# A change to a kernel

A Trainium2 kernel in raw Bass. Each change is traced through the code before it is run; then its result is given, and at the end why.

## The inputs

From the reference program:

~~~python
kernel_name = 'mk_conv_seq_d2_conv_nchw256_95fe4f'
~~~

The reference program's inputs, by name, type and shape:

~~~text
x: float32 [4, 256, 64, 64]
L0_conv_Wq: float32 [32, 256]
L0_conv_bq: float32 [32]
L0_conv_Wk: float32 [32, 256]
L0_conv_bk: float32 [32]
L0_conv_Wv: float32 [256, 256]
L0_conv_bv: float32 [256]
L0_conv_gamma: float32 [1]
L1_conv_theta_w: float32 [32, 256]
L1_conv_theta_b: float32 [32]
L1_conv_phi_w: float32 [32, 256]
L1_conv_phi_b: float32 [32]
L1_conv_g_w: float32 [128, 256]
L1_conv_g_b: float32 [128]
L1_conv_out_w: float32 [256, 128]
L1_conv_out_b: float32 [256]
L1_conv_gamma: float32 [1]
~~~

## The kernel

This version passes the check below.

~~~python
from collections import namedtuple
from contextlib import ExitStack
import concourse.bass as bass
from concourse import mybir
B, C, N = 4, 256, 4096
P = 128
DK = C // 8
DV = C // 2
CT = C // P
R3 = 3 * DK
CH = 512
NCH = N // CH
SUBS = CH // P
IMG_W = 64
PW = IMG_W // 2
KT = (N // P, N // 4 // P)
KC = (N // CH, N // 4 // CH)
VT = (CT, 1)
WCOLS = 2 * P + C + DV
W_KQ, W_V, W_G = (0, P), 2 * P, 2 * P + C
COL_KQ, COL_BV, COL_BG, COL_BO, COL_G0, COL_G1 = (0, 1), 2, 4, 5, 7, 8
NCOLS = 9
PHASE = NCH * KT[0], NCH * KT[1]
IMAGE = sum(PHASE)
TILES = B * IMAGE
RING = 4
SRING = 3
AHEAD, SPLIT_AHEAD, SUM_AHEAD = 3, 2, 2
QSLOTS = 12
ASLOTS, PSLOTS = 4, 2
X0, X1, Y, S0, S1, S2, O0, A = range(8)
Job = namedtuple("Job", "name l b c k")
Entry = namedtuple("Entry", "place job")
def tile_no(l, b, n, t=0):
    return b * IMAGE + l * PHASE[0] + n * KT[l] + t
def tile_at(g):
    b, r = divmod(g, IMAGE)
    l = int(r >= PHASE[0])
    n, t = divmod(r - l * PHASE[0], KT[l])
    return l, b, n, t
def chunk_no(l, b, n):
    return (2 * b + l) * NCH + n
def chunk_before(l, b, n):
    k = chunk_no(l, b, n) - 1
    return (k // NCH % 2, k // (2 * NCH), k % NCH) if k >= 0 else None
def wide(l, b, n):
    return l == 0 and n < NCH - 1
def gated(l, b):
    return l == 1 or b == 0
def begin_step(h, ahead):
    l, b, _, _ = tile_at(h)
    return max(h - ahead, tile_no(l, b, 0) if gated(l, b) else 0)
def begun_at(g, ahead):
    return [h for h in range(g, min(g + ahead + 1, TILES)) if begin_step(h, ahead) == g]
def make_plan():
    before, during, bank = {}, {}, {}
    def on(job, at):
        bank[job] = at
        return job
    def maxima(l, b, n, kc, sub, at):
        return on(Job("ST", l, b, n, kc * SUBS + sub), at)
    def project0(b, c, banks):
        k, v0, v1 = banks
        return (on(Job("K0", 0, b, c, 0), k), Job("K0L", 0, b, c, 0),
                on(Job("V0", 0, b, c, 0), v0), Job("V0L", 0, b, c, 0),
                on(Job("V0", 0, b, c, 1), v1), Job("V0L", 0, b, c, 1))
    def rounding(l, b, c):
        return [Job("X", l, b, c, 0)] + [Job("XL", l, b, c, k) for k in range(CT)]
    def put(g, place, *jobs):
        for job in jobs:
            during.setdefault(g, []).append(Entry(place, job))
    turn = [X1, Y, S0, S1, S2]
    st_turn = [X0, O0, A]
    begin = [*rounding(0, 0, 0), *rounding(0, 0, 1)]
    for c in range(NCH):
        k, kl, v0, vl0, v1, vl1 = project0(0, c, [turn[(3 * c + i) % len(turn)] for i in range(3)])
        st = [maxima(0, 0, 0, c - 1, s, st_turn[(4 * c + s) % 3]) for s in range(SUBS)] if c else []
        begin += st[:2] + [k, v0, kl] + st[2:] + [vl0, v1, vl1]
        if c + 2 < NCH:
            begin += rounding(0, 0, c + 2)
    begin += [maxima(0, 0, 0, NCH - 1, s, (X0, O0, A, X1)[s]) for s in range(SUBS)]
    begin.append(on(Job("M", 0, 0, 0, 0), X0))
    before[0] = begin
    for b in range(B):
        more = b + 1 < B
        for n in range(NCH):
            g = tile_no(0, b, n)
            prev = chunk_before(0, b, n)
            if prev is not None:
                if wide(*prev):
                    for k in range(SUBS):
                        put(g + 1 + k, 1, Job("R", *prev, k))
                    put(g + 1 + SUBS, 1, Job("D2", *prev, 0))
                else:
                    put(g, 1, on(Job("D2", *prev, 0), X1))
                if prev[0] == 0:
                    c, h = prev[2], g + 1 + SUBS
                    put(h + 1, 1, Job("N", *prev, 0))
                    put(h + 3, 1, Job("N", *prev, 1))
                    put(h + 5, 1, Job("X", 1, b, c, 0))
                    put(h + 6, 1, Job("XL", 1, b, c, 0))
                    put(h + 8, 1, Job("XL", 1, b, c, 1))
                    put(h + 10, 1, on(Job("K1", 1, b, c, 0), X1))
                    put(h + 11, 1, Job("K1K", 1, b, c, 0), Job("K1Q", 1, b, c, 0))
                    put(h + 12, 1, Job("K1M", 1, b, c, 0), Job("K1L", 1, b, c, 0))
                    put(h + 13, 3, on(Job("G1", 1, b, c, 0), X1))
                    put(h + 15, 1, on(Job("T1", 1, b, c, 0), X1))
                    put(h + 16, 1, Job("T1L", 1, b, c, 0))
                else:
                    for k in range(CT):
                        put(g + 3 + 2 * k, 1, on(Job("Z", *prev, k), X1))
                        put(g + 3 + 1 + 2 * k, 1, Job("ZA", *prev, k))
            put(g + 22, 1, Job("XB", 0, b, n, 0))
            if n + 1 < NCH:
                steps = sorted(([(t, 3 if t else 1, X0) for t in range(25)]
                         + [(t, 1, X1) for t in (8, 11, 14, 22, 23, 24, 25)]), key=lambda e: e[:2])
                for i, (t, place, at) in enumerate(steps):
                    put(g + t, place, maxima(0, b, n + 1, i // SUBS, i % SUBS, at))
                put(g + 27, 1, Job("M", 0, b, n + 1, 0))
            else:
                for i, (t, place, at) in enumerate([(t, 3, X0) for t in range(28)]):
                    put(g + t, place, maxima(1, b, i // SUBS, 0, i % SUBS, at))
                if more:
                    for c in range(2):
                        put(g + 20 + 5 * c, 1, Job("X", 0, b + 1, c, 0))
                        put(g + 21 + 5 * c, 1, Job("XL", 0, b + 1, c, 0))
                        put(g + 23 + 5 * c, 1, Job("XL", 0, b + 1, c, 1))
            if wide(0, b, n):
                put(g + KT[0] - SUM_AHEAD, 3, Job("PL", 0, b, n, 0))
            if wide(0, b, n):
                put(g + KT[0], 1, on(Job("D1", 0, b, n, 0), X1))
            else:
                put(g + KT[0] - 1, 2, on(Job("D1", 0, b, n, 0), X1))
        last, c = (0, b, NCH - 1), NCH - 1
        d2 = on(Job("D2", *last, 0), X0)
        k1, g1 = on(Job("K1", 1, b, c, 0), X0), on(Job("G1", 1, b, c, 0), S0)
        t1 = on(Job("T1", 1, b, c, 0), S0)
        st = [maxima(1, b, 0, 1, s, (X1, Y, S1, S2)[s]) for s in range(SUBS)]
        m0 = on(Job("M", 1, b, 0, 0), X1)
        add = [Job("N", *last, k) for k in range(CT)]
        rnd = rounding(1, b, c)
        k1k, k1q, k1m, k1l = (Job(name, 1, b, c, 0) for name in ("K1K", "K1Q", "K1M", "K1L"))
        t1l = Job("T1L", 1, b, c, 0)
        if more:
            k0, k0l, v00, v00l, v01, v01l = project0(b + 1, 0, (S1, Y, S0))
            k1_, k1_l, v10, v10l, v11, v11l = project0(b + 1, 1, (S2, X1, S1))
            k2, k2l, v20, v20l, v21, v21l = project0(b + 1, 2, (O0, Y, X1))
            before[tile_no(1, b, 0)] = [
                d2, k0, v00, *add, v01, *rnd, k0l, v00l, v01l, k1_, v10, k1_l, v10l, v11, v11l,
                k1, *rounding(0, b + 1, 2), k1k, g1, k1m, t1, *rounding(0, b + 1, 3), *st, k2, v20, m0,
                k1q, k1l, t1l, k2l, v20l]
        else:
            before[tile_no(1, b, 0)] = [d2, *add, *rnd, k1, k1k, g1, k1m, t1, *st, m0, k1q, k1l, t1l]
        for n in range(NCH):
            g = tile_no(1, b, n)
            if n:
                prev = (1, b, n - 1)
                put(g, 1, on(Job("D2", *prev, 0), X0))
                for k in range(CT):
                    put(g + 2 + 2 * k, 3, on(Job("Z", *prev, k), X0))
                    put(g + 2 + 1 + 2 * k, 3, Job("ZA", *prev, k))
                if n + 1 < NCH:
                    put(g, 1, Job("M", 1, b, n + 1, 0))
                if n in (4, 5):
                    for i in range(2):
                        put(g + 5 + i, 1, maxima(1, b, NCH - 1, 0, 2 * (n - 4) + i, X1))
            else:
                for s in range(SUBS):
                    put(g + s, 3, maxima(1, b, 1, 1, s, X0))
                put(g + 5, 1, Job("M", 1, b, 1, 0))
            put(g + KT[1] - 1, 2, on(Job("D1", 1, b, n, 0), X0))
            if n + 2 < NCH:
                for s, (t, place) in enumerate(((4, 3), (5, 3), (6, 3), (7, 3))):
                    put(g + t, place, maxima(1, b, n + 2, 1, s, Y))
            if more:
                if n < NCH - 1:
                    for s, (t, place, at) in enumerate(((2, 3, Y), (3, 3, Y), (5, 3, X0), (6, 3, X0))):
                        put(g + t, place, maxima(0, b + 1, 0, n, s, at))
                if n == NCH - 2:
                    for s in range(SUBS):
                        put(g + 4 + s, 3, maxima(0, b + 1, 0, NCH - 1, s, Y))
                if n == NCH - 1:
                    put(g, 1, Job("M", 0, b + 1, 0, 0))
        if more:
            g = tile_no(1, b, 0)
            put(g, 1, v21)
            put(g + 1, 1, v21l)
            k_at = {3: 2, 4: 8 + 3, 5: 16 + 4, 6: 32 + 1, 7: 40 + 1}
            v_at = {3: (5, 8), 4: (8 + 6, 16 + 1), 5: (24, 24 + 3),
                    6: (PHASE[1] + 8, PHASE[1] + 11), 7: (PHASE[1] + 14, PHASE[1] + 17)}
            for c in range(3, NCH):
                k, kl, v0, vl0, v1, vl1 = project0(b + 1, c, (X1, X1, X1))
                put(g + k_at[c], 3, k)
                put(g + k_at[c] + 2, 1, kl)
                put(g + v_at[c][0], 3, v0)
                put(g + v_at[c][0] + 2, 1, vl0)
                put(g + v_at[c][1], 3, v1)
                put(g + v_at[c][1] + 2, 1, vl1)
            for c, t in ((4, 4), (5, 8 + 4), (6, 16 + 5), (7, 24 + 6)):
                put(g + t, 1, Job("X", 0, b + 1, c, 0))
                put(g + t, 3, Job("XL", 0, b + 1, c, 0))
                put(g + t + 2, 1, Job("XL", 0, b + 1, c, 1))
    tail = (1, B - 1, NCH - 1)
    end = [on(Job("D2", *tail, 0), X0)]
    end += [on(Job("Z", *tail, k), (X0, X1)[k]) for k in range(CT)] + [Job("ZA", *tail, k) for k in range(CT)]
    for entries in during.values():
        entries.sort(key=lambda e: e.place)
    return before, during, end, bank
BEFORE, DURING, END, BANK = make_plan()
def job_order():
    for g in range(TILES):
        for job in BEFORE.get(g, ()):
            yield job
        for entry in DURING.get(g, ()):
            yield entry.job
    for job in END:
        yield job
USE, USES = {}, [0] * 8
ROUND, HIGH = {}, {}
LAST_READ = []
ROW_OF = {}
for _job in job_order():
    if _job in BANK:
        USE[_job] = USES[BANK[_job]]
        USES[BANK[_job]] += 1
    if _job.name == "X":
        ROUND[_job] = len(ROUND)
        LAST_READ.append(Job("G1", 1, _job.b, _job.c, 0) if _job.l else Job("V0", 0, _job.b, _job.c, 1))
    if _job.name in ("M", "D2") and _job not in BANK and not (_job.name == "D2" and wide(*_job[1:4])):
        ROW_OF[_job] = sum(j.name == _job.name for j in ROW_OF)
    if _job.name in ("K0", "V0", "K1Q", "K1K", "T1"):
        HIGH[_job] = len(HIGH)
LAST_MAX, LAST_ON_Y, LAST_ON = {}, {}, {}
for _job in job_order():
    if _job.name == "ST":
        LAST_MAX[_job[1:4]] = _job
    if BANK.get(_job) == Y:
        LAST_ON_Y[_job.b + 1 if _job.l else _job.b] = _job
for _g, _jobs in BEFORE.items():
    for _job in _jobs:
        if _job in BANK and BANK[_job] >= S0:
            LAST_ON[_g, BANK[_job]] = _job
def build(nc, x_d, w_d, wo_d, cols_d, y_d):
    f32, f32r = mybir.dt.float32, mybir.dt.float32r
    ALU, ACT, AX = mybir.AluOpType, mybir.ActivationFunctionType, mybir.AxisListType
    x_v = x_d.rearrange("b (t p) n -> p (b t) n", p=P)
    y_v = y_d.rearrange("b (t p) n -> p (b t) n", p=P)
    w_v = w_d.rearrange("(t p) m -> p t m", p=P)
    spill_v = nc.dram_tensor("spill", [B, C, N], f32, kind="Internal").ap().rearrange("b (t p) n -> p (b t) n", p=P)
    ctx = ExitStack()
    with ctx:
        def sb(name, shape, dt=f32):
            return ctx.enter_context(nc.sbuf_tensor(name, shape, dt))
        def pb(name):
            return ctx.enter_context(nc.psum_tensor(name, [P, CH], f32))
        def sem(name):
            return ctx.enter_context(nc.semaphore(name))
        xa = [sb(f"xa{i}", [P, CT, CH]) for i in range(ASLOTS)]
        xp = [sb(f"xp{i}", [P, CT, CH]) for i in range(PSLOTS)]
        keys = (sb("keys0", [P, KT[0] * P], f32r), sb("keys1", [P, KT[1] * P], f32r))
        queries = sb("queries", [P, QSLOTS, CH], f32r)
        vh = (sb("vh0", [P, KT[0], C], f32r), sb("vh1", [P, KT[1], DV], f32r))
        vl = (sb("vl0", [P, KT[0], C], f32r), sb("vl1", [P, KT[1], DV], f32r))
        prob = sb("prob", [P, RING, CH])
        prob_h = sb("prob_h", [P, RING, CH], f32r)
        prob_l = sb("prob_l", [P, RING, CH], f32r)
        xh = [sb(f"xh{i}", [P, CT, CH], f32r) for i in range(2)]
        xl = [sb(f"xl{i}", [P, CT, CH], f32r) for i in range(2)]
        w_sb = prob[:, :, :].rearrange("p i c -> p (i c)")[:, 0:CT * WCOLS].rearrange("p (t m) -> p t m", t=CT)
        wh = sb("wh", [P, CT, WCOLS], f32r)
        wl = sb("wl", [P, CT, WCOLS], f32r)
        wo = sb("wo", [DV, C])
        cols = sb("cols", [P, NCOLS])
        gbv = sb("gbv", [P, CT])
        cb = sb("cb", [P, CT])
        ident = sb("ident", [P, P])
        ident_r = sb("ident_r", [P, P], f32r)
        ones = sb("ones", [P, 1])
        mx0 = sb("mx0", [P, SUBS, KC[0]])
        mx1 = sb("mx1", [P, NCH, SUBS, KC[1]])
        nm_wide = sb("nm_wide", [P, SUBS, R3 + 2], f32r)
        nm_cols, nm_turned = sb("nm_cols", [P, DK], f32r), sb("nm_turned", [P, DK])
        psums, psums_l = sb("psums", [P, CH], f32r), sb("psums_l", [P, CH], f32r)
        ones_r = sb("ones_r", [P, P], f32r)
        rsum = sb("rsum", [P, SUBS])
        osb = sb("osb", [P, CT, CH])
        zc = sb("zc", [P, CT, CH])
        gpool = sb("gpool", [P, P])
        ppool = sb("ppool", [2 * DK, P])
        s_ps = [pb(f"s_ps{i}") for i in range(SRING)]
        o_ps = [pb(f"o_ps{i}") for i in range(2)]
        acc = pb("acc")
        aux = (pb("aux0"), pb("aux1"), o_ps[1], *s_ps, o_ps[0], acc)
        w_in, cols_in = sem("w_in"), sem("cols_in")
        xa_in = [sem(f"xa_in{i}") for i in range(ASLOTS)]
        xa_out = [sem(f"xa_out{i}") for i in range(ASLOTS)]
        xp_in = [sem(f"xp_in{i}") for i in range(PSLOTS)]
        pool_setup, dve_setup, act_setup, pe_setup = (
            sem("pool_setup"), sem("dve_setup"), sem("act_setup"), sem("pe_setup"))
        s_full, p_ready, ph_ready, pl_ready = sem("s_full"), sem("p_ready"), sem("ph_ready"), sem("pl_ready")
        av_done, acc_done = sem("av_done"), sem("acc_done")
        full = [sem(f"full{i}") for i in range(len(aux))]
        free = [sem(f"free{i}") for i in range(len(aux))]
        xh_ready, xl_ready, high_ready = sem("xh_ready"), sem("xl_ready"), sem("high_ready")
        xb_ready, x1_ready, y_ready = sem("xb_ready"), sem("x1_ready"), sem("y_ready")
        ppool_ready, key1_ready = sem("ppool_ready"), sem("key1_ready")
        mx_chain, rsum_ready, normed = sem("mx_chain"), sem("rsum_ready"), sem("normed")
        nm_turn, nm_in = sem("nm_turn"), sem("nm_in")
        low_sums, inverted = sem("low_sums"), sem("inverted")
        psums_ready, o_act, o_dve = sem("psums_ready"), sem("o_act"), sem("o_dve")
        def chunk(n):
            return slice(n * CH, (n + 1) * CH)
        def q_slot(l, b, n):
            return chunk_no(l, b, n) % QSLOTS
        def image0(b, n):
            return b * NCH + n
        def a_slot(l, b, n):
            k = chunk_no(l, b, n)
            return k % ASLOTS, k // ASLOTS
        def x_of(b, c):
            p = image0(b, c)
            if p < ASLOTS:
                return xa[p], xa_in[p], 16
            p -= ASLOTS
            return xp[p % PSLOTS], xp_in[p % PSLOTS], 16 * (p // PSLOTS + 1)
        def wait(eng, sem_, value):
            if value > 0:
                eng.wait_ge(sem_, value)
        def wait_full(eng, job):
            eng.wait_ge(full[BANK[job]], USE[job] + 1)
        def wait_free(eng, job):
            eng.wait_ge(free[BANK[job]], USE[job] + 1)
        def wait_scaled(eng, l, b, c):
            wait_free(eng, Job("D1" if wide(l, b, c) else "D2", l, b, c, 0))
        KQ_K, KQ_Q, NM = slice(0, 2 * DK), slice(2 * DK, R3), slice(R3, R3 + 2)
        Q_PAD = slice(2 * DK, P)
        K1, LK, LQ = slice(0, DK), slice(2 * DK, R3), slice(DK, 2 * DK)
        block = ctx.enter_context(nc.Block())
        @block.sync
        def _(sp):
            def load_p(p):
                b, c = divmod(p, NCH)
                dst, loaded, _ = x_of(b, c)
                sp.dma_start(dst[:, :, :], x_v[:, b * CT:(b + 1) * CT, chunk(c)]).then_inc(loaded, 16)
            def load_a(l, b, n):
                slot, _ = a_slot(l, b, n)
                source = spill_v if l else x_v
                sp.dma_start(xa[slot][:, :, :], source[:, b * CT:(b + 1) * CT, chunk(n)]).then_inc(xa_in[slot], 16)
            def store_a(l, b, n):
                slot, turn = a_slot(l, b, n)
                target = y_v if l else spill_v
                if l:
                    sp.wait_ge(y_ready, CT * image0(b, n) + CT)
                else:
                    sp.wait_ge(x1_ready, CT * image0(b, n) + CT)
                sp.dma_start(target[:, b * CT:(b + 1) * CT, chunk(n)], xa[slot][:, :, :]).then_inc(xa_out[slot], 16)
            def reload(l, b, n):
                nxt = chunk_no(l, b, n) + ASLOTS
                if nxt < B * 2 * NCH:
                    slot, turn = a_slot(l, b, n)
                    sp.wait_ge(xa_out[slot], 16 * (turn + 1))
                    if l == 0:
                        sp.wait_ge(xl_ready, CT * ROUND[Job("X", 1, b, n, 0)] + CT)
                    load_a(nxt // NCH % 2, nxt // (2 * NCH), nxt % NCH)
            def entry(job):
                name, l, b, c, k = job
                row = chunk_no(l, b, c)
                if name in ("N", "ZA") and k == CT - 1:
                    store_a(l, b, c)
                elif name == "XL" and l == 1 and k == CT - 1:
                    reload(0, b, c)
                elif name == "M" and job in ROW_OF:
                    i = ROW_OF[job]
                    sp.wait_ge(nm_turn, i + 1)
                    row = queries[NM, q_slot(l, b, c), :].bitcast(f32).rearrange("h (s i r) -> h s i r", i=SUBS, r=DK)
                    for q in range(SUBS):
                        sp.dma_start(row[:, :, q, :], nm_turned[q * DK:q * DK + 2 * SUBS, :]).then_inc(nm_in, 16)
            for p in range(ASLOTS + PSLOTS):
                load_p(p)
            late = {}
            with nc.allow_non_contiguous_dma(reason="rows of one value per partition"):
                for g in range(TILES):
                    for job in late.get(g, ()):
                        reload(*job[1:4])
                    for job in BEFORE.get(g, ()):
                        entry(job)
                    for e in DURING.get(g, ()):
                        entry(e.job)
                        if e.job.name == "ZA" and e.job.k == CT - 1:
                            late.setdefault(g + 2, []).append(e.job)
                for job in END:
                    entry(job)
            for slot in range(ASLOTS):
                sp.wait_ge(xa_out[slot], 16 * (B * 2 * NCH // ASLOTS))
        @block.gpsimd
        def _(pool):
            nc.gpsimd.memset(ident[:, :], 0.0).then_inc(pool_setup, 1)
            nc.gpsimd.memset(ones[:, :], 1.0)
            nc.gpsimd.memset(ones_r[:, :].bitcast(f32), 1.0)
            nc.gpsimd.memset(nm_wide[:, :, :].bitcast(f32), 0.0)
            nc.gpsimd.memset(nm_cols[:, :].bitcast(f32), 0.0)
            pool.wait_ge(pool_setup, 1)
            nc.gpsimd.affine_select(out=ident[:, :], in_=ident[:, :], compare_op=ALU.not_equal, fill=1.0,
                                    base=0, pattern=[[-1, P]], channel_multiplier=1).then_inc(pool_setup, 1)
            def split_prob(h):
                i = h % RING
                pool.wait_ge(ph_ready, h + 1)
                wait(pool, av_done, h - RING + 1)
                nc.gpsimd.tensor_tensor(out=prob_l[:, i, :], in0=prob[:, i, :], in1=prob_h[:, i, :].bitcast(f32),
                                        op=ALU.subtract).then_inc(pl_ready, 1)
            def entry(job):
                name, l, b, c, k = job
                if name == "XL":
                    r = ROUND[Job("X", l, b, c, 0)]
                    src = xa[a_slot(0, b, c)[0]] if l else x_of(b, c)[0]
                    pool.wait_ge(xh_ready, r + 1)
                    nc.gpsimd.tensor_tensor(out=xl[r % 2][:, k, :], in0=src[:, k, :],
                                            in1=xh[r % 2][:, k, :].bitcast(f32),
                                            op=ALU.subtract).then_inc(xl_ready, 1)
                elif name == "N":
                    slot, _ = a_slot(0, b, c)
                    pool.wait_ge(xb_ready, CT * image0(b, c) + CT)
                    if k == 0:
                        pool.wait_ge(normed, image0(b, c) + 1)
                    else:
                        wait_scaled(pool, 0, b, c)
                    nc.gpsimd.tensor_tensor(out=xa[slot][:, k, :], in0=osb[:, k, :], in1=xa[slot][:, k, :],
                                            op=ALU.add).then_inc(x1_ready, 1)
                elif name == "ZA":
                    slot, turn = a_slot(1, b, c)
                    pool.wait_ge(xa_in[slot], 16 * (turn + 1))
                    wait_free(pool, Job("Z", 1, b, c, k))
                    nc.gpsimd.tensor_tensor(out=xa[slot][:, k, :], in0=zc[:, k, :], in1=xa[slot][:, k, :],
                                            op=ALU.add).then_inc(y_ready, 1)
            for g in range(TILES):
                for job in BEFORE.get(g, ()):
                    entry(job)
                for h in begun_at(g, SPLIT_AHEAD):
                    split_prob(h)
                for e in DURING.get(g, ()):
                    entry(e.job)
            for job in END:
                entry(job)
        @block.scalar
        def _(act):
            act.dma_start(w_sb, w_v).then_inc(w_in, 16)
            act.dma_start(wo[:, :], wo_d).then_inc(cols_in, 16)
            act.dma_start(cols[:, :], cols_d).then_inc(cols_in, 16)
            act.wait_ge(cols_in, 32)
            for ct in range(CT):
                nc.scalar.activation(gbv[:, ct:ct + 1], cols[:, COL_BV + ct:COL_BV + ct + 1], ACT.Copy,
                                     scale=cols[:, COL_G0:COL_G0 + 1]).then_inc(act_setup, 1)
            def load_p(p):
                b, c = divmod(p, NCH)
                dst, loaded, _ = x_of(b, c)
                act.dma_start(dst[:, :, :], x_v[:, b * CT:(b + 1) * CT, chunk(c)]).then_inc(loaded, 16)
            def exps(h):
                i, s = h % RING, h % SRING
                act.wait_ge(s_full, h + 1)
                wait(act, pl_ready, h - RING + 1)
                wait(act, acc_done, h - RING + 1)
                nc.scalar.activation(prob[:, i, :], s_ps[s][:, :], ACT.Exp).then_inc(p_ready, 1)
                wait(act, av_done, h - RING + 1)
                nc.scalar.activation(prob_h[:, i, :], s_ps[s][:, :], ACT.Exp).then_inc(ph_ready, 1)
            def copy_o(l, b, n):
                act.wait_ge(av_done, tile_no(l, b, n, KT[l] - 1) + 1)
                prev = chunk_before(l, b, n)
                if prev is not None:
                    if prev[0] == 0:
                        act.wait_ge(x1_ready, CT * image0(*prev[1:]) + CT)
                    else:
                        wait_scaled(act, *prev)
                nc.scalar.activation(osb[:, 0, :], o_ps[0][:, :], ACT.Copy).then_inc(o_act, 1)
            def copy_acc(l, b, n):
                prev = chunk_before(l, b, n)
                if prev is not None:
                    wait_full(act, Job("D1", *prev, 0))
                act.wait_ge(acc_done, tile_no(l, b, n, KT[l] - 1) + 1)
                if not wide(l, b, n):
                    wait(act, y_ready, CT * (image0(b, n) - 1) + 1 if l and n else CT * NCH * b)
                nc.scalar.activation(psums[:, :] if wide(l, b, n) else zc[:, 0, :], acc[:, :],
                                     ACT.Copy).then_inc(psums_ready, 1)
            def biased(l, dst, src, rows):
                return nc.scalar.activation(dst, src, ACT.Identity, bias=cols[rows, COL_KQ[l]:COL_KQ[l] + 1])
            def entry(job):
                name, l, b, c, k = job
                bank = aux[BANK[job]] if job in BANK else None
                if name == "X":
                    r = ROUND[job]
                    if l:
                        src = xa[a_slot(0, b, c)[0]]
                        act.wait_ge(x1_ready, CT * image0(b, c) + CT)
                    else:
                        src, loaded, count = x_of(b, c)
                        act.wait_ge(loaded, count)
                    if r >= 2:
                        wait_full(act, LAST_READ[r - 2])
                    nc.scalar.activation(xh[r % 2][:, :, :], src[:, :, :], ACT.Copy).then_inc(xh_ready, 1)
                elif name == "XB":
                    slot, turn = a_slot(0, b, c)
                    act.wait_ge(xa_in[slot], 16 * (turn + 1))
                    if image0(b, c) < ASLOTS:
                        act.wait_ge(xl_ready, CT * ROUND[Job("X", 0, 0, c, 0)] + CT)
                    for ct in range(CT):
                        nc.scalar.activation(xa[slot][:, ct, :], xa[slot][:, ct, :], ACT.Identity,
                                             bias=gbv[:, ct:ct + 1]).then_inc(xb_ready, 1)
                elif name in ("K0", "K1Q"):
                    q = queries[:, q_slot(l, b, c), :]
                    if l:
                        job = Job("K1", 1, b, c, 0)
                        bank = aux[BANK[job]]
                    wait_full(act, job)
                    if l == 0:
                        biased(0, keys[0][KQ_K, chunk(c)], bank[KQ_K, :], KQ_K)
                    biased(l, q[Q_PAD, :], bank[Q_PAD, :], Q_PAD)
                    biased(l, q[0:DK, :], bank[KQ_Q, :], KQ_Q).then_inc(high_ready, 1)
                elif name == "K1K":
                    act.wait_ge(ppool_ready, image0(b, c) + 1)
                    biased(1, keys[1][KQ_K, c * P:(c + 1) * P], ppool[:, :], KQ_K).then_inc(high_ready, 1)
                elif name == "V0":
                    wait_full(act, job)
                    at = c * SUBS + 2 * k
                    nc.scalar.activation(vh[0][:, at:at + 2, :], bank[:, :].rearrange("p (t m) -> p t m", t=2),
                                         ACT.Copy).then_inc(high_ready, 1)
                    p = image0(b, c) + PSLOTS
                    if k == 1 and ASLOTS + PSLOTS <= p < B * NCH:
                        load_p(p)
                elif name == "T1":
                    wait_full(act, job)
                    nc.scalar.activation(vh[1][:, c, :], bank[:, 0:P], ACT.Copy).then_inc(high_ready, 1)
                elif name == "Z":
                    j = image0(b, c)
                    wait(act, y_ready, CT * (j - 1) + k + 1)
                    wait_full(act, Job("D1", 1, b, c, 0))
                    wait_full(act, job)
                    nc.scalar.activation(zc[:, k, :], bank[:, :], ACT.Identity, bias=cb[:, k:k + 1],
                                         scale=cols[:, COL_G1:COL_G1 + 1]).then_inc(free[BANK[job]], 1)
            act.wait_ge(act_setup, 2)
            act.wait_ge(dve_setup, 4)
            for g in range(TILES):
                l, b, n, t = tile_at(g)
                if t == 0 and g:
                    copy_o(*chunk_before(l, b, n))
                for job in BEFORE.get(g, ()):
                    entry(job)
                if t == KT[l] - SUM_AHEAD:
                    copy_acc(l, b, n)
                for h in begun_at(g, AHEAD):
                    exps(h)
                for e in DURING.get(g, ()):
                    entry(e.job)
            copy_o(1, B - 1, NCH - 1)
            for job in END:
                entry(job)
        @block.vector
        def _(dve):
            nc.vector.memset(keys[0][R3:P, :].bitcast(f32), 1.0)
            nc.vector.memset(keys[1][R3:P, :].bitcast(f32), 1.0)
            dve.wait_ge(w_in, 16)
            nc.vector.tensor_copy(wh[:, :, :], w_sb).then_inc(dve_setup, 1)
            dve.wait_ge(dve_setup, 1)
            nc.vector.tensor_tensor(out=wl[:, :, :], in0=w_sb, in1=wh[:, :, :].bitcast(f32),
                                    op=ALU.subtract).then_inc(dve_setup, 1)
            dve.wait_ge(cols_in, 32)
            dve.wait_ge(pool_setup, 2)
            nc.vector.tensor_copy(ident_r[:, :], ident[:, :])
            dve.wait_ge(pe_setup, 1)
            nc.vector.tensor_tensor(out=cb[:, :], in0=cols[:, COL_BO:COL_BO + CT], in1=aux[X0][:, 0:CT],
                                    op=ALU.add).then_inc(dve_setup, 1)
            dve.wait_ge(dve_setup, 3)
            nc.vector.tensor_scalar(cb[:, :], cb[:, :], cols[:, COL_G1:COL_G1 + 1], None,
                                    ALU.mult).then_inc(dve_setup, 1)
            def add_prob(h):
                l, b, n, t = tile_at(h)
                i = h % RING
                dve.wait_ge(p_ready, h + 1)
                if t == 0:
                    wait(dve, psums_ready, chunk_no(l, b, n))
                    prev = chunk_before(l, b, n)
                    if prev is not None and wide(*prev):
                        dve.wait_ge(low_sums, prev[1] * (NCH - 1) + prev[2] + 1)
                    if (h, A) in LAST_ON:
                        wait_free(dve, LAST_ON[h, A])
                elif t == 1:
                    nc.vector.tensor_tensor(out=acc[:, :], in0=prob[:, (h - 1) % RING, :], in1=prob[:, i, :],
                                            op=ALU.add).then_inc(acc_done, 2)
                else:
                    dve.wait_ge(acc_done, h)
                    nc.vector.tensor_tensor(out=acc[:, :], in0=prob[:, i, :], in1=acc[:, :],
                                            op=ALU.add).then_inc(acc_done, 1)
            def copy_o(b, n):
                dve.wait_ge(av_done, tile_no(0, b, n, KT[0] - 1) + 1)
                prev = chunk_before(0, b, n)
                if prev is not None:
                    if prev[0] == 0:
                        dve.wait_ge(x1_ready, CT * image0(*prev[1:]) + CT)
                    else:
                        wait_full(dve, Job("Z", *prev, CT - 1))
                nc.vector.tensor_copy(osb[:, 1, :], o_ps[1][:, :]).then_inc(o_dve, 1)
            def low(dst, src, scalar, hi):
                if scalar is None:
                    return nc.vector.tensor_tensor(out=dst, in0=src, in1=hi.bitcast(f32), op=ALU.subtract)
                return nc.vector.scalar_tensor_tensor(out=dst, in0=src, scalar=scalar, in1=hi.bitcast(f32),
                                                      op0=ALU.add, op1=ALU.subtract)
            def pool_max(dst, src):
                return nc.vector.tensor_reduce(
                    out=dst.rearrange("p (h w) -> p h w", w=PW),
                    in_=src.rearrange("p (h a w b) -> p h w a b", a=2, b=2, w=PW), axis=AX.XY, op=ALU.max)
            chained = [0]
            def chain(ins):
                ins.then_inc(mx_chain, 1)
                chained[0] += 1
                dve.wait_ge(mx_chain, chained[0])
            def maximum(job):
                _, l, b, n, k = job
                bank = aux[BANK[job]]
                kc, sub = divmod(k, SUBS)
                dst = mx1[:, n, sub, kc:kc + 1] if l else mx0[:, sub, kc:kc + 1]
                wait_full(dve, job)
                ins = nc.vector.tensor_reduce(out=dst, in_=bank[:, :], axis=AX.X, op=ALU.max)
                if LAST_MAX[l, b, n] != job:
                    ins.then_inc(free[BANK[job]], 1)
                    return
                chain(ins)
                nm = bank[:, 0:SUBS]
                chain(nc.vector.tensor_reduce(out=nm, in_=mx1[:, n, :, :] if l else mx0[:, :, :], axis=AX.X,
                                              op=ALU.max, negate=True))
                rows = Job("M", l, b, n, 0)
                if rows in BANK:
                    hi, lo = nm_wide[:, :, R3], nm_wide[:, :, R3 + 1]
                else:
                    hi, lo = nm_cols[:, 0:SUBS], nm_cols[:, SUBS:2 * SUBS]
                chain(nc.vector.tensor_copy(hi, nm))
                nc.vector.tensor_tensor(out=lo, in0=nm, in1=hi.bitcast(f32), op=ALU.subtract).then_inc(free[BANK[job]], 1)
                if rows not in BANK:
                    dve.wait_ge(free[BANK[job]], USE[job] + 1)
                    wait(dve, nm_in, 16 * SUBS * ROW_OF[rows])
                    nc.vector.transpose(out=nm_turned[:, :], in_=nm_cols[:, :].bitcast(f32)).then_inc(nm_turn, 1)
            def entry(job):
                name, l, b, c, k = job
                bank = aux[BANK[job]] if job in BANK else None
                if name == "ST":
                    maximum(job)
                elif name == "M" and job in BANK:
                    wait_full(dve, job)
                    nc.vector.tensor_copy(queries[NM, q_slot(l, b, c), :], bank[NM, :]).then_inc(
                        free[BANK[job]], 1)
                elif name == "PL":
                    dve.wait_ge(psums_ready, chunk_no(l, b, c) + 1)
                    nc.vector.tensor_tensor(out=psums_l[:, :], in0=acc[:, :], in1=psums[:, :].bitcast(f32),
                                            op=ALU.subtract).then_inc(low_sums, 1)
                elif name == "D1" and not wide(l, b, c):
                    wait_full(dve, job)
                    nc.vector.reciprocal(rsum[:, :], bank[:, 0:SUBS]).then_inc(free[BANK[job]], 1)
                elif name == "R":
                    sums = Job("D1", l, b, c, 0)
                    bank = aux[BANK[sums]]
                    wait_full(dve, sums)
                    at = slice(k * P, (k + 1) * P)
                    nc.vector.reciprocal(bank[:, at], bank[:, at]).then_inc(inverted, 1)
                elif name == "D2":
                    if job in BANK:
                        wait_full(dve, job)
                        recip, done = bank, free[BANK[job]]
                    else:
                        sums = Job("D1", l, b, c, 0)
                        dve.wait_ge(inverted, SUBS * (b * (NCH - 1) + c + 1))
                        recip, done = aux[BANK[sums]], free[BANK[sums]]
                    dve.wait_ge(o_act, chunk_no(l, b, c) + 1)
                    prev = chunk_before(l, b, c)
                    if l == 0:
                        for ct in range(CT):
                            if ct == 1:
                                dve.wait_ge(o_dve, image0(b, c) + 1)
                            nc.vector.scalar_tensor_tensor(
                                out=osb[:, ct, :], in0=osb[:, ct, :], scalar=cols[:, COL_G0:COL_G0 + 1],
                                in1=recip[:, :], op0=ALU.mult, op1=ALU.mult).then_inc(
                                    normed if ct == 0 else done, 1)
                    else:
                        if prev[0] == 0:
                            dve.wait_ge(x1_ready, CT * image0(*prev[1:]) + CT)
                        else:
                            wait_full(dve, Job("Z", *prev, CT - 1))
                        nc.vector.tensor_tensor(out=osb[:, 1, :], in0=osb[:, 0, :], in1=recip[:, :],
                                                op=ALU.mult).then_inc(done, 1)
                elif name == "G1":
                    wait_full(dve, job)
                    prev = image0(b, c) - 1
                    if prev >= 0:
                        wait_full(dve, Job("T1", 1, prev // NCH, prev % NCH, 0))
                    pool_max(gpool[:, :], bank[:, :]).then_inc(free[BANK[job]], 1)
                elif name == "K1":
                    wait_full(dve, job)
                    prev = image0(b, c) - 1
                    if prev >= 0:
                        dve.wait_ge(high_ready, HIGH[Job("K1K", 1, prev // NCH, prev % NCH, 0)] + 1)
                        dve.wait_ge(key1_ready, prev + 1)
                    pool_max(ppool[:, :], bank[KQ_K, :]).then_inc(ppool_ready, 1)
                elif name == "K1M":
                    at = slice(c * P, (c + 1) * P)
                    dve.wait_ge(high_ready, HIGH[Job("K1K", 1, b, c, 0)] + 1)
                    dve.wait_ge(ppool_ready, image0(b, c) + 1)
                    low(keys[1][LK, at], ppool[K1, :], cols[K1, COL_KQ[1]:COL_KQ[1] + 1],
                        keys[1][K1, at]).then_inc(key1_ready, 1)
                elif name in ("K0L", "K1L"):
                    src_job = Job(name[:2], l, b, c, 0)
                    bank = aux[BANK[src_job]]
                    q = queries[:, q_slot(l, b, c), :]
                    if l == 0:
                        dve.wait_ge(high_ready, HIGH[src_job] + 1)
                        low(keys[0][LK, chunk(c)], bank[K1, :], cols[K1, COL_KQ[0]:COL_KQ[0] + 1],
                            keys[0][K1, chunk(c)])
                    else:
                        dve.wait_ge(high_ready, HIGH[Job("K1Q", 1, b, c, 0)] + 1)
                    low(q[LQ, :], bank[KQ_Q, :], cols[KQ_Q, COL_KQ[l]:COL_KQ[l] + 1],
                        q[KQ_Q, :]).then_inc(free[BANK[src_job]], 1)
                elif name == "V0L":
                    src_job = Job("V0", 0, b, c, k)
                    at = c * SUBS + 2 * k
                    dve.wait_ge(high_ready, HIGH[src_job] + 1)
                    low(vl[0][:, at:at + 2, :], aux[BANK[src_job]][:, :].rearrange("p (t m) -> p t m", t=2), None,
                        vh[0][:, at:at + 2, :]).then_inc(free[BANK[src_job]], 1)
                elif name == "T1L":
                    src_job = Job("T1", 1, b, c, 0)
                    dve.wait_ge(high_ready, HIGH[src_job] + 1)
                    low(vl[1][:, c, :], aux[BANK[src_job]][:, 0:P], None,
                        vh[1][:, c, :]).then_inc(free[BANK[src_job]], 1)
            for g in range(TILES):
                l, b, n, t = tile_at(g)
                prev = chunk_before(l, b, n)
                if t == 0 and prev is not None and prev[0] == 0:
                    copy_o(*prev[1:])
                for job in BEFORE.get(g, ()):
                    entry(job)
                fresh = t == KT[l] - SUM_AHEAD
                if not fresh:
                    for h in begun_at(g, SUM_AHEAD):
                        add_prob(h)
                for e in DURING.get(g, ()):
                    entry(e.job)
                if fresh:
                    for h in begun_at(g, SUM_AHEAD):
                        add_prob(h)
            for job in END:
                entry(job)
        @block.tensor
        def _(pe):
            mm = nc.tensor.matmul
            pe.wait_ge(cols_in, 32)
            for ct in range(CT):
                last = mm(aux[X0][:, ct:ct + 1], wo[:, ct * P:(ct + 1) * P], cols[:, COL_BG:COL_BG + 1],
                          start=True, stop=True)
            last.then_inc(pe_setup, 1)
            pe.wait_ge(dve_setup, 4)
            def scores(h):
                l, b, n, t = tile_at(h)
                if t == 0:
                    rows = Job("M", l, b, n, 0)
                    if rows in BANK:
                        wait_free(pe, rows)
                    else:
                        pe.wait_ge(nm_in, 16 * SUBS * (ROW_OF[rows] + 1))
                wait(pe, ph_ready, h - SRING + 1)
                if (begin_step(h, AHEAD), S0 + h % SRING) in LAST_ON:
                    wait_free(pe, LAST_ON[begin_step(h, AHEAD), S0 + h % SRING])
                mm(s_ps[h % SRING][:, :], keys[l][:, t * P:(t + 1) * P], queries[:, q_slot(l, b, n), :],
                   start=True, stop=True).then_inc(s_full, 1)
            def value(parts, l, t, ct):
                return parts[l][:, t, ct * P:(ct + 1) * P]
            def attend(h, ct):
                l, b, n, t = tile_at(h)
                if ct == 0:
                    if t == 0:
                        prev = chunk_before(l, b, n)
                        if prev is not None:
                            pe.wait_ge(o_act, chunk_no(l, b, n))
                            if prev[0] == 0:
                                pe.wait_ge(o_dve, image0(*prev[1:]) + 1)
                        if n == 0 and l == 0:
                            wait_free(pe, LAST_ON_Y[b])
                        if (h, O0) in LAST_ON:
                            wait_free(pe, LAST_ON[h, O0])
                    if n == 0:
                        wait_free(pe, Job("T1", 1, b, t, 0) if l else Job("V0", 0, b, t // SUBS, t % SUBS // 2))
                    pe.wait_ge(ph_ready, h + 1)
                i = h % RING
                mm(o_ps[ct][:, :], value(vh, l, t, ct), prob_h[:, i, :], start=t == 0, stop=False)
                if ct == 0:
                    pe.wait_ge(pl_ready, h + 1)
                mm(o_ps[ct][:, :], value(vh, l, t, ct), prob_l[:, i, :], start=False, stop=False)
                last = mm(o_ps[ct][:, :], value(vl, l, t, ct), prob_h[:, i, :], start=False, stop=t == KT[l] - 1)
                if ct == VT[l] - 1:
                    last.then_inc(av_done, 1)
            def conv(dst, w0, width, r):
                first = True
                pe.wait_ge(xh_ready, r + 1)
                for kt in range(CT):
                    for w in (wh, wl):
                        mm(dst, w[:, kt, w0:w0 + width], xh[r % 2][:, kt, :], start=first, stop=False)
                        first = False
                for kt in range(CT):
                    pe.wait_ge(xl_ready, CT * r + kt + 1)
                    last = mm(dst, wh[:, kt, w0:w0 + width], xl[r % 2][:, kt, :], start=False, stop=kt == CT - 1)
                return last
            def entry(job):
                if job not in BANK:
                    return
                name, l, b, c, k = job
                at, dst = BANK[job], aux[BANK[job]]
                wait(pe, free[at], USE[job])
                if at == Y and l == 1 or at == Y and b > 0:
                    pe.wait_ge(o_dve, image0(b if l else b - 1, NCH - 1) + 1)
                if at == O0 and b > 0:
                    pe.wait_ge(o_act, chunk_no(0, b - 1, NCH - 1) + 1)
                if name == "ST":
                    kc, sub = divmod(k, SUBS)
                    if l:
                        pe.wait_ge(key1_ready, image0(b, 4 * kc + 3) + 1)
                    else:
                        wait_free(pe, Job("K0", 0, b, kc, 0))
                    wait_free(pe, Job("K1" if l else "K0", l, b, c, 0))
                    last = mm(dst[:, :], queries[:, q_slot(l, b, c), sub * P:(sub + 1) * P],
                              keys[l][:, chunk(kc)], start=True, stop=True)
                elif name == "M":
                    wait_free(pe, LAST_MAX[l, b, c])
                    for s in range(SUBS):
                        last = mm(dst[0:R3 + 2, s * P:(s + 1) * P], nm_wide[:, s, :], ident_r[:, :], start=True, stop=True)
                elif name == "D1":
                    pe.wait_ge(psums_ready, chunk_no(l, b, c) + 1)
                    if wide(l, b, c):
                        mm(dst[:, :], ones_r[:, :], psums[:, :], start=True, stop=False)
                        pe.wait_ge(low_sums, b * (NCH - 1) + c + 1)
                        last = mm(dst[:, :], ones_r[:, :], psums_l[:, :], start=False, stop=True)
                    for s in range(0 if wide(l, b, c) else SUBS):
                        last = mm(dst[:, s:s + 1], zc[:, 0, s * P:(s + 1) * P], ones[:, 0:1], start=True, stop=True)
                elif name == "D2":
                    wait_free(pe, Job("D1", l, b, c, 0))
                    for s in range(SUBS):
                        last = mm(dst[:, s * P:(s + 1) * P], rsum[:, s:s + 1].broadcast_to([P, P]), ident[:, :],
                                  start=True, stop=True)
                elif name == "Z":
                    wait_scaled(pe, l, b, c)
                    last = mm(dst[:, :], wo[:, k * P:(k + 1) * P], osb[:, 1, :], start=True, stop=True)
                elif name in ("K0", "K1"):
                    last = conv(dst[:, :], W_KQ[l], P, ROUND[Job("X", l, b, c, 0)])
                elif name == "G1":
                    last = conv(dst[:, :], W_G, DV, ROUND[Job("X", 1, b, c, 0)])
                elif name == "T1":
                    wait_free(pe, Job("G1", 1, b, c, 0))
                    last = nc.tensor.transpose(dst[:, 0:P], gpool[:, :], ident[:, :])
                elif name == "V0":
                    r = ROUND[Job("X", 0, b, c, 0)]
                    pe.wait_ge(xl_ready, CT * r + CT)
                    for i in range(2):
                        pos = slice((2 * k + i) * P, (2 * k + i + 1) * P)
                        part = dst[:, i * C:(i + 1) * C]
                        first = True
                        for kt in range(CT):
                            for w in (wh, wl):
                                mm(part, xh[r % 2][:, kt, pos], w[:, kt, W_V:W_V + C], start=first, stop=False)
                                first = False
                        for kt in range(CT):
                            last = mm(part, xl[r % 2][:, kt, pos], wh[:, kt, W_V:W_V + C], start=False,
                                      stop=kt == CT - 1)
                last.then_inc(full[at], 1)
            for g in range(TILES):
                l, b, n, t = tile_at(g)
                entries = DURING.get(g, ())
                def entries_at(place):
                    for e in entries:
                        if e.place == place:
                            entry(e.job)
                for job in BEFORE.get(g, ()):
                    entry(job)
                fresh = g in BEFORE
                for h in begun_at(g, AHEAD):
                    if not (fresh and h == g + SRING):
                        scores(h)
                entries_at(1)
                attend(g, 0)
                entries_at(2)
                if VT[l] > 1:
                    attend(g, 1)
                if fresh:
                    scores(g + SRING)
                entries_at(3)
            for job in END:
                entry(job)
def kernel(x, L0_conv_Wq, L0_conv_bq, L0_conv_Wk, L0_conv_bk, L0_conv_Wv, L0_conv_bv, L0_conv_gamma,
           L1_conv_theta_w, L1_conv_theta_b, L1_conv_phi_w, L1_conv_phi_b, L1_conv_g_w, L1_conv_g_b,
           L1_conv_out_w, L1_conv_out_b, L1_conv_gamma):
    import numpy as np
    import concourse.bacc as bacc
    from concourse.bass_utils import run_bass_kernel_spmd
    def stacked(k, q, axis):
        return np.concatenate([np.asarray(k), np.asarray(k), np.asarray(q)], axis=axis)
    def padded(rows):
        return np.concatenate([rows, np.zeros((P - R3, C), np.float32)], axis=0)
    w = np.concatenate([padded(stacked(L0_conv_Wq, L0_conv_Wk, 0)).T,
                        padded(stacked(L1_conv_phi_w, L1_conv_theta_w, 0)).T,
                        np.asarray(L0_conv_Wv).T, np.asarray(L1_conv_g_w).T], axis=1)
    cols = np.zeros((P, NCOLS), np.float32)
    cols[:R3, COL_KQ[0]] = stacked(L0_conv_bq, L0_conv_bk, 0)
    cols[:R3, COL_KQ[1]] = stacked(L1_conv_phi_b, L1_conv_theta_b, 0)
    cols[:, COL_BV:COL_BV + CT] = np.asarray(L0_conv_bv).reshape(CT, P).T
    cols[:, COL_BG] = np.asarray(L1_conv_g_b)
    cols[:, COL_BO:COL_BO + CT] = np.asarray(L1_conv_out_b).reshape(CT, P).T
    cols[:, COL_G0] = np.broadcast_to(np.asarray(L0_conv_gamma), (P,))
    cols[:, COL_G1] = np.broadcast_to(np.asarray(L1_conv_gamma), (P,))
    arrays = {
        "x": np.ascontiguousarray(np.asarray(x).reshape(B, C, N)),
        "w_in": np.ascontiguousarray(w),
        "w_out": np.ascontiguousarray(np.asarray(L1_conv_out_w).T),
        "columns": cols,
    }
    f32 = mybir.dt.float32
    nc = bacc.Bacc("TRN2", target_bir_lowering=False, num_devices=1)
    ins = [nc.dram_tensor(k, a.shape, f32, kind="ExternalInput").ap() for k, a in arrays.items()]
    y = nc.dram_tensor("y", (B, C, N), f32, kind="ExternalOutput").ap()
    build(nc, *ins, y)
    r = run_bass_kernel_spmd(nc, [arrays], core_ids=[0])
    return r.results[0]["y"].reshape(B, C, IMG_W, IMG_W)
~~~

## The check

Each version is built for the chip and then run in the instruction-level simulator with its race detector on. The run must end, and the outputs must be finite and agree with the reference within bounds. A version can fail by a data race, a semaphore race, a deadlock, NaN or inf, wrong values, a read of memory that it has not written, or a refusal by the build. The simulator fills memory that was never written with NaN and refuses most reads of bytes that still belong to an earlier tile. The race detector takes semaphore waits and drains, with what follows from them, as order. Queue order serves between TensorE's matmuls and transposes, except in the row-tile case below; on another engine it does not order a compute instruction's write after an earlier compute instruction's read, whatever the distance. It also counts as data races, when nothing orders them, two engines on one PSUM bank and 32-partition quadrant, reads included; two matmuls from different row tiles of one tiling mode into one bank and quadrant; and two Pool instructions in which different Q7 cores both read or both write the same 16 partitions, the cores being counted from each operand's start partition. A wait on an engine's compute instruction covers its earlier compute instructions. Most reads of SBUF or PSUM bytes last written under another tensor's name are refused, padding included.

## Change 1, to the kernel above

~~~diff
--- before.py
+++ after.py
@@ -112,8 +112,8 @@
                         put(g + 3 + 1 + 2 * k, 1, Job("ZA", *prev, k))
             put(g + 22, 1, Job("XB", 0, b, n, 0))
             if n + 1 < NCH:
-                steps = sorted(([(t, 3 if t else 1, X0) for t in range(25)]
-                         + [(t, 1, X1) for t in (8, 11, 14, 22, 23, 24, 25)]), key=lambda e: e[:2])
+                steps = sorted([(t, 3 if t else 1, X0) for t in range(25) if t not in (3, 6)]
+                               + [(t, 1, X1) for t in (8, 9, 11, 13, 14, 22, 23, 24, 25)], key=lambda e: e[:2])
                 for i, (t, place, at) in enumerate(steps):
                     put(g + t, place, maxima(0, b, n + 1, i // SUBS, i % SUBS, at))
                 put(g + 27, 1, Job("M", 0, b, n + 1, 0))
@@ -581,7 +581,9 @@
                         dve.wait_ge(low_sums, prev[1] * (NCH - 1) + prev[2] + 1)
                     if (h, A) in LAST_ON:
                         wait_free(dve, LAST_ON[h, A])
-                elif t == 1:
+                    if l:
+                        nc.vector.tensor_copy(acc[:, :], prob[:, i, :]).then_inc(acc_done, 1)
+                elif t == 1 and l == 0:
                     nc.vector.tensor_tensor(out=acc[:, :], in0=prob[:, (h - 1) % RING, :], in1=prob[:, i, :],
                                             op=ALU.add).then_inc(acc_done, 2)
                 else:
~~~

### Trace

1. The diff, in order.
- Hunk 1: `steps` for layer 0, n + 1 < NCH. The X0 maxima at t = 3 and t = 6 go away, and X1 maxima (place 1) at t = 9 and t = 13 are added. Touches aux0, aux1, and `full`/`free` of X0 and X1.
- Hunk 2: in `add_prob`, for l = 1 and t = 0, a `tensor_copy` of prob slot i into `acc` with `acc_done` +1.
- Hunk 2, next line: `elif t == 1 and l == 0`, so l = 1, t = 1 takes the `else` branch with +1. Touches bank `acc`, `prob`, `acc_done`.

2. Count of maxima. Before: 25 + 7 = 32. Now: 23 + 9 = 32. `i // SUBS` runs 0..7 and `i % SUBS` runs 0..3, so all 32 score blocks are still produced. The last step is t = 25, ahead of M at g + 27. `LAST_MAX` and `USE` are computed from the plan and follow it. The count closes.

3. Hunk 2, first trip in layer 1: h = 256 (b = 0, n = 0, t = 0). Chunk 7 ends with `acc_done` 256. DVE waits `p_ready` >= 257 and `psums_ready` >= 8, so `copy_acc` of chunk 7 has read `acc`. The copy makes `acc_done` 257. At h = 257, `dve.wait_ge(acc_done, h)` needs 257 and is met by the copy; the add makes 258. Middle, h = 260: waits 260, gives 261. Last of the chunk, h = 263: gives 264, as `copy_acc` needs.

4. Could the copy lose prob data or race on the bank? `exps(260)` rewrites slot 0 after `acc_done` >= 257, which is now the copy itself. Its read is finished by then. `acc` was last read by ACT before `psums_ready`, and TensorE uses bank A only in BEFORE[0]. In layer 0, the t = 1 add still gives +2 (h = 321: 320 to 322). The operands are fp32 SBUF to fp32 PSUM on VectorE, and the Trainium skill's PSUM page permits 4-byte writes there. Hunk 2 closes.

5. Which other jobs hold X1 in a layer 0 chunk? For a wide prev: D1 at g, R at g + 1..4, D2 at g + 5. Then K1 at g + 15 with K1L at g + 17, G1 at g + 18, T1 at g + 20 with T1L at g + 21. With n = 1, image 0: the ST jobs at 9, 13 lie between g + 5 and g + 15, with no other X1 holder open. Each is filled and freed inside its own entry. These chunks close.

6. At n = 0 with b >= 1, values left from the previous image also use X1. `g = tile_no(1, b, 0)` and `v_at[6] = (PHASE[1] + 8, PHASE[1] + 11)`, with PHASE[1] = 64. For b = 0: g = 256, so `V0(1, c=6, k=0)` sits at 320 + 8 = 328, place 3, and its `V0L` at 330, place 1. The second is at 331, place 3, with V0L at 333. For c = 7: 334/336 and 337/339.

7. Is the ST at t = 13 (step 333, place 1) harmful? V0L is also at 333, place 1. It was put during the b = 0 loop, the ST during b = 1, and the sort by place is stable. DVE therefore runs V0L first, then the ST. That one closes by list order.

8. Now the ST at t = 9, step 329, place 1. The plan order on X1 is V0(6,0) at 328 place 3, ST at 329, V0L at 330. So USE[ST] = USE[V0] + 1 = u + 1. PE at 329 does `wait(pe, free[at], USE[job])`, needing `free[X1]` >= u + 1. The increment to u + 1 is the V0's own release, and only `low(...).then_inc(free[BANK[src_job]], 1)` in V0L gives it.

9. What does DVE do at 329? It enters the same list; `maximum(job)` does `wait_full(dve, job)`, i.e. `full[X1]` >= u + 2. That increment is the ST matmul that PE has not issued. V0L lies at step 330, later in DVE's program, behind this blocking wait. Could another source raise `free[X1]`? Each use of the bank releases once, and all earlier uses are already counted in u. None is left.

10. The former X1 steps 8, 11, 14 were at place 1, each before the place 3 V0 of that step and after the previous V0L (330, 333). Step 9 is the one that falls inside an open V0 holding. The cycle PE waits DVE, DVE waits PE is independent of timing.

11. Image 0 and the layer 1 phase before step 329 show no fault: the copy of hunk 2 is ordered by `psums_ready` and `acc_done`. The forecast is a deadlock at step 329, certain on every schedule, with PE on `free[X1]` and DVE on `full[X1]`.

Verdict before the run: it deadlocks (chance of passing: 3 in 100).

### Result

The version deadlocked.

~~~text
DeadlockException: Deadlock detected!
simulate(): machine quiescent with 7 timeline(s) still parked — deadlock:
  Core 0: ACT waits for PE, PE waits for ACT.
  Core 0: ACT is stuck at I-7571 (EventSemaphore, just before kernel.py:462): s_full (Sem116) is 333 and must be >= 334. PE I-28281 (Matmult, kernel.py:768) would add 1, but comes 11 instructions after I-28265, where PE is stuck; 946 more instructions would add to it.
  Core 0: PE is stuck at I-28265 (EventSemaphore, just before kernel.py:824): free1 (Sem131) is 121 and must be >= 122. ACT I-9815 (Activation, kernel.py:536) would add 1, but comes 1162 instructions after I-7571, where ACT is stuck; 337 more instructions would add to it.
  Core 0: PL is stuck at I-1836 (EventSemaphore, just before kernel.py:409): ph_ready (Sem118) is 333 and must be >= 334. ACT I-7574 (Activation, kernel.py:464) would add 1, but comes 2 instructions after I-7571, where ACT is stuck; 946 more instructions would add to it.
  Core 0: SP is stuck at I-206 (DMACopy, kernel.py:377): nm_turn (Sem149) is 15 and must be >= 16. DVE I-16646 (StreamTranspose, kernel.py:640) would add 1, but comes 64 instructions after I-16535, where DVE is stuck; 43 more instructions would add to it.
  Core 0: DVE is stuck at I-16535 (TensorReduce, kernel.py:622): full1 (Sem123) is 122 and must be >= 123. PE I-28266 (Matmult, kernel.py:824) would add 1, but comes 1 instruction after I-28265, where PE is stuck; 336 more instructions would add to it.
~~~

## Trying a fix

Step 8 found this fault. PE's free1 is 121 and needs 122, the u + 1 that `V0L` owes at step 330. DVE at step 329 needs full1 123, the u + 2 of PE's unissued maximum. The repair here puts that maximum behind the release.

~~~diff
--- before.py
+++ after.py
@@ -114,5 +114,5 @@
             if n + 1 < NCH:
                 steps = sorted([(t, 3 if t else 1, X0) for t in range(25) if t not in (3, 6)]
-                               + [(t, 1, X1) for t in (8, 9, 11, 13, 14, 22, 23, 24, 25)], key=lambda e: e[:2])
+                               + [(t, 1, X1) for t in (8, 10, 11, 13, 14, 22, 23, 24, 25)], key=lambda e: e[:2])
                 for i, (t, place, at) in enumerate(steps):
                     put(g + t, place, maxima(0, b, n + 1, i // SUBS, i % SUBS, at))
~~~

At t = 10 of a new image, `V0L` was entered by the earlier image's loop, so the stable sort runs it before the maximum, as at t = 13. Later chunks have `X1` clear between `D2` at 5 and `K1` at 15. All 32 maxima remain and the last stays at 25. The accumulator copy keeps its counts. The remaining risk is a fault that the deadlock at step 329 hid, and none shows in the waits. Chance of passing: 93 in 100.

The patched version passed the check.

The pass confirms that the `X1` maximum at t = 10, listed behind `V0L`, no longer closes the wait cycle; the patched version was not run on a chip. The patch cures the fault and keeps nine maxima on `X1`, eight at the steps of change 1 and one moved from t = 9 to t = 10, and the accumulator copy. It gives up t = 9 for every chunk, also for image 0 and for n >= 1, where step 9 met no open holding. Neither hunk was tested alone.

## Why change 1 failed

Where one in-order engine both releases a use of a bank and waits for the fill of the next use, the release must stand before that wait in its program. The rule comes from PE's `wait(pe, free[at], USE[job])` and from the in-order DVE program, which holds both `V0L` and `maximum`. Before the change, the `X1` maxima at 8, 11 and 14 all fell outside the open holdings. The waits are in the program and circular on in-order engine streams, so a chip would hang too.

The trace in hindsight. The forecast was right, by the real cause. Steps 8 and 9 decided it, and the message bears out their u + 1 and u + 2 with u = 121. The message's headline pairs PE with ACT and names a far later `Z` of ACT as an increment of free1. The increment to 122 is that of `V0L` by the plan order, and the DVE line shows DVE parked in front of it. The patched version keeps hunk 2 and the `X1` maximum at t = 13 for every n with n + 1 < NCH, so the closings in steps 2, 3, 4 and 7 stand in the simulator. The ST at 333, closed in step 7 by list order, was not reached in the failing run; in the patched version it runs and passes, and the ST at 330 rests on the same order.

To carry over. When a job is moved to a new step on a shared PSUM bank, list every fill and release on that bank for each image, including jobs scheduled from an earlier loop, and check that the new use does not fall between a fill and the later release that the same consumer engine must issue.
